# A change to a kernel

A Trainium2 kernel in Tile. Each change is traced through the code before it is run; then its result is given, and at the end why.

## The inputs

From the reference program:

~~~python
kernel_name = 'mk_gnn_preln_d1_gnn_r8_08bc4e'
_drawn_inputs = setup_inputs
def setup_inputs(seed: int=0):
    np.random.seed(seed)
    _w = jnp.asarray
    def _rec_inputs():
        import jax
        import jax.numpy as jnp
        _gk = jax.random.key(seed)
        x = -0.0003713 + 1 * jax.random.normal(jax.random.fold_in(_gk, 1), (12500, 128), jnp.float32)
        _s = jax.random.randint(jax.random.fold_in(_gk, 2), (200000,), 0, 12500, jnp.int32)
        _d = jax.random.randint(jax.random.fold_in(_gk, 3), (200000,), 0, 12500, jnp.int32)
        _loop = jnp.arange(12500, dtype=jnp.int32)
        src = jnp.concatenate([_s, _d, _loop])
        dst = jnp.concatenate([_d, _s, _loop])
        _o = jnp.argsort(dst, stable=True)
        src = src[_o]
        dst = dst[_o]
        edge_attr_48 = -4.21973e-05 + 0.999841 * jax.random.normal(jax.random.fold_in(_gk, 12), (412500, 48), jnp.float32)
        return (x, src, dst, edge_attr_48)
    x, src, dst, edge_attr_48 = _rec_inputs()
    def _L0_gnn_setup():
        import jax, jax.numpy as jnp
        import numpy as np
        N_NODES = 12500
        N_EDGES = 200000
        NODE_DIM = 128
        EDGE_DIM = 48
        GLOBAL_DIM = 64
        N_GRAPHS = 64
        HIDDEN = 256
        key = jax.random.key(seed)
        ks = jax.random.split(key, 9)
        nodes = jax.random.normal(ks[0], (N_NODES, NODE_DIM), dtype=jnp.float32)
        edges = jax.random.normal(ks[1], (N_EDGES, EDGE_DIM), dtype=jnp.float32)
        edge_index = jax.random.randint(ks[2], (2, N_EDGES), 0, N_NODES, dtype=jnp.int64)
        batch = jnp.sort(jax.random.randint(ks[3], (N_NODES,), 0, N_GRAPHS, dtype=jnp.int64))
        graph_globals = jax.random.normal(ks[4], (N_GRAPHS, GLOBAL_DIM), dtype=jnp.float32)
        in_dim = NODE_DIM + EDGE_DIM + GLOBAL_DIM
        s1 = 1.0 / np.sqrt(in_dim)
        s2 = 1.0 / np.sqrt(HIDDEN)
        W1 = jax.random.uniform(ks[5], (in_dim, HIDDEN), minval=-s1, maxval=s1, dtype=jnp.float32)
        b1 = jax.random.uniform(ks[6], (HIDDEN,), minval=-s1, maxval=s1, dtype=jnp.float32)
        W2 = jax.random.uniform(ks[7], (HIDDEN, NODE_DIM), minval=-s2, maxval=s2, dtype=jnp.float32)
        b2 = jax.random.uniform(ks[8], (NODE_DIM,), minval=-s2, maxval=s2, dtype=jnp.float32)
        return {'nodes': nodes, 'edges': edges, 'edge_index': edge_index, 'batch': batch, 'graph_globals': graph_globals, 'W1': W1, 'b1': b1, 'W2': W2, 'b2': b2}
    _L0_gnn_all = _L0_gnn_setup()
    _L0_gnn_in = {k: v for k, v in _L0_gnn_all.items() if k in ('graph_globals', 'W1', 'b1', 'W2', 'b2')}
    del _L0_gnn_all
    return {'x': x, 'src': src, 'dst': dst, 'edge_attr_48': edge_attr_48, 'L0_gnn_graph_globals': _L0_gnn_in['graph_globals'], 'L0_gnn_W1': _L0_gnn_in['W1'], 'L0_gnn_b1': _L0_gnn_in['b1'], 'L0_gnn_W2': _L0_gnn_in['W2'], 'L0_gnn_b2': _L0_gnn_in['b2']}
def setup_inputs(seed=0):
    import zlib
    import numpy as np
    out = dict(_drawn_inputs(seed))
    spreads = {}
    factors = {'L0_gnn_b1': 4.149}
    for name, (base, spread) in spreads.items():
        noise = np.random.default_rng([zlib.crc32(name.encode()), seed]).standard_normal(out[name].shape)
        drawn = base * np.exp(spread * noise) if base else spread * noise
        out[name] = jnp.asarray(drawn.astype(out[name].dtype))
    for name, factor in factors.items():
        out[name] = (out[name] * factor).astype(out[name].dtype)
    return out
~~~

## The kernel

This version passes the check below.

~~~python
from contextlib import ExitStack
import concourse.bass as bass
import concourse.tile as tile
from concourse import mybir
from concourse.bass import ds
from concourse.masks import make_identity
from concourse._compat import with_exitstack
F32 = mybir.dt.float32
I32 = mybir.dt.int32
AF = mybir.ActivationFunctionType
OP = mybir.AluOpType
AX = mybir.AxisListType
DVE = mybir.EngineType.DVE
P = 128
EPS = 1e-5
@with_exitstack
def kernel_body(
    ctx: ExitStack,
    tc: tile.TileContext,
    x: bass.AP,
    dst: bass.AP,
    edge_attr: bass.AP,
    graph_globals: bass.AP,
    W1: bass.AP,
    b1: bass.AP,
    W2: bass.AP,
    b2: bass.AP,
    out: bass.AP,
):
    nc = tc.nc
    N, D = x.shape
    E, DE = edge_attr.shape
    G = graph_globals.shape[1]
    H = W1.shape[1]
    T = 8
    CE = P * T
    CG = 4
    GE = CG * CE
    STEP = N * CE // E
    SL = 8
    W = 48
    WG = STEP * (CG - 1) + W
    WA = 64
    HI = 64
    K2 = HI + DE
    NCH = -(-E // CE)
    NFULL = E // CE
    TAIL = E - NFULL * CE
    NG = -(-E // GE)
    NB = -(-NCH // P)
    NH = H // P
    R = 4
    BN = R * P
    XB = 4
    EARLY = 6
    MARGIN = 64
    GSTEP = CG * STEP
    blocks = []
    n0 = 0
    if N % BN:
        assert (N % BN) % R == 0
        blocks.append((0, N % BN // R))
        n0 = N % BN
    while n0 < N:
        blocks.append((n0, P))
        n0 += BN
    supers = [[j] for j in range(len(blocks)) if blocks[j][1] < P]
    rest = [j for j in range(len(blocks)) if blocks[j][1] == P]
    supers += [rest[i:i + XB] for i in range(0, len(rest), XB)]
    ready = [min(NG - 1, -(-(a + R * m + MARGIN) // GSTEP) - 1) for a, m in blocks]
    const = ctx.enter_context(tc.tile_pool(name="const", bufs=1))
    big = ctx.enter_context(tc.tile_pool(name="big", bufs=1))
    psum = ctx.enter_context(tc.tile_pool(name="ps_agg", bufs=1, space=bass.MemoryType.PSUM))
    rel = big.tile([P, NB * P, T], F32)
    aggT = big.tile([P, N + SL + WG], F32)
    brow = const.tile([1, NB * P], F32)
    lo_i = const.tile([1, NG], I32)
    span = const.tile([P, NB, 2], F32)
    bad = const.tile([1, 1], I32)
    first = const.tile([1, NG], I32)
    with nc.allow_non_contiguous_dma(reason="a hundred numbers, once"):
        nf = E // GE
        nc.sync.dma_start(first[:, :nf], dst[:nf * GE].rearrange("(a g e) -> a g e", a=1, e=GE)[:, :, 0])
        if nf < NG:
            nc.sync.dma_start(first[:, nf:NG], dst[None, nf * GE:nf * GE + 1])
    one = const.tile([1, 1], F32)
    nc.gpsimd.memset(one, 1.0)
    steps = const.tile([1, NG, CG], F32)
    nc.gpsimd.iota(steps, pattern=[[0, NG], [STEP, CG]], base=-SL, channel_multiplier=0,
                   allow_small_or_imprecise_dtypes=True)
    least = const.tile([1, NG], F32)
    nc.gpsimd.iota(least, pattern=[[GSTEP, NG]], base=-MARGIN, channel_multiplier=0,
                   allow_small_or_imprecise_dtypes=True)
    ident = const.tile([P, P], F32)
    make_identity(nc, ident)
    iota = const.tile([P, WA], F32)
    nc.gpsimd.iota(iota, pattern=[[1, WA]], base=0, channel_multiplier=0,
                   allow_small_or_imprecise_dtypes=True)
    eps = const.tile([P, 1], F32)
    nc.gpsimd.memset(eps, EPS)
    nc.gpsimd.memset(aggT, 0.0)
    nc.gpsimd.memset(span, 0.0)
    warm = const.tile([P, 1], F32)
    nc.scalar.activation(warm, eps, AF.Sqrt, bias=eps)
    acc = []
    for i in range(3):
        ps = psum.tile([P, 512], F32, name=f"ps{i}")
        nc.vector.memset(ps, 0.0)
        acc.append(ps)
    lo_f = const.tile([1, NG], F32)
    nc.vector.tensor_scalar(lo_f, first, 0.0, float(N - 1), OP.max, OP.min)
    nc.vector.tensor_copy(lo_i, lo_f)
    nc.vector.tensor_tensor(brow[:, :NG * CG].rearrange("a (g k) -> a g k", k=CG), steps,
                            lo_f[:, :, None].to_broadcast([1, NG, CG]), OP.add)
    w1h = const.tile([D, H], F32)
    w1a = const.tile([P, H], F32)
    w1u = const.tile([G, H], F32)
    w2 = const.tile([P, NH, D], F32)
    b1_sb = const.tile([P, NH], F32)
    u = const.tile([G, 1], F32)
    b2_sb = const.tile([P, D], F32)
    bias = const.tile([P, NH], F32)
    nc.gpsimd.memset(w1a, 0.0)
    def load_weights():
        nc.scalar.dma_start(w1h, W1[0:D])
        nc.scalar.dma_start(w1a[0:DE], W1[D:D + DE])
        nc.scalar.dma_start(w1a[HI:K2], W1[D:D + DE])
        nc.scalar.dma_start(w1u, W1[D + DE:D + DE + G])
        nc.scalar.dma_start(w2, W2.rearrange("(a p) d -> p a d", p=P))
        with nc.allow_non_contiguous_dma(reason="a few hundred numbers, once"):
            nc.scalar.dma_start(b1_sb, b1.rearrange("(a p) -> p a", p=P))
            nc.scalar.dma_start(u, graph_globals[0:1].rearrange("a g -> g a"))
        nc.scalar.dma_start(b2_sb, b2[None, :].to_broadcast([P, D]))
    ep = ctx.enter_context(tc.tile_pool(name="edges", bufs=8))
    ohp = ctx.enter_context(tc.tile_pool(name="oh", bufs=3))
    def load_edges(e, c0, n):
        f = min(n, NFULL - c0)
        if f:
            nc.sync.dma_start(
                e[:, :f], edge_attr[c0 * CE:(c0 + f) * CE].rearrange("(c p t) d -> p c (t d)", p=P, t=T))
        if f < n:
            last = TAIL // T
            nc.gpsimd.memset(e[:, f], 0.0)
            nc.sync.dma_start(
                e[:last, f], edge_attr[NFULL * CE:NFULL * CE + last * T].rearrange("(p t) d -> p (t d)", t=T))
            if TAIL % T:
                nc.sync.dma_start(
                    e[last:last + 1, f, :(TAIL % T) * DE],
                    edge_attr[None, NFULL * CE + last * T:E].rearrange("a t d -> a (t d)"))
    def group(g):
        c0 = g * CG
        n = min(CG, NCH - c0)
        wg = STEP * (n - 1) + W
        e = ep.tile([P, CG, T * DE], F32, name="e")
        load_edges(e, c0, n)
        oh = ohp.tile([P, CG * T, W], F32, name="oh")
        r = rel[:, c0:c0 + n, :].rearrange("p c t -> p (c t)")
        nc.vector.tensor_tensor(
            oh[:, :n * T], iota[:, None, :W].to_broadcast([P, n * T, W]),
            r[:, :, None].to_broadcast([P, n * T, W]), OP.is_equal)
        ps = acc[g % len(acc)]
        for k in range(n):
            for t in range(T):
                h = HI * (t % 2)
                nc.tensor.matmul(
                    ps[h:h + DE, STEP * k:STEP * k + W], e[:, k, t * DE:(t + 1) * DE], oh[:, k * T + t, :],
                    start=(k == 0 and t < 2), stop=(k == n - 1 and t >= T - 2), skip_group_check=True)
        return ps, wg
    def first_node(g):
        _, at = nc.values_load_multi_w_load_instructions(
            lo_i[0:1, g:g + 1], engines=[DVE], min_val=0, max_val=N - 1,
            skip_runtime_bounds_check_because="clamped to 0..N-1 on the chip")
        return at[0]
    def add(g, ps, wg):
        at = first_node(g)
        nc.vector.tensor_tensor(aggT[:K2, ds(at, wg)], aggT[:K2, ds(at, wg)], ps[:K2, :wg], OP.add)
    with tc.tile_pool(name="dst", bufs=2) as dp, tc.tile_pool(
        name="ps_dst", bufs=2, space=bass.MemoryType.PSUM
    ) as ps_dst:
        def load_dst(b):
            rows = min(P, NCH - b * P)
            full = min(P, NFULL - b * P)
            di = dp.tile([P, CE], I32, name="di")
            if full:
                nc.sync.dma_start(
                    di[:full], dst[b * P * CE:(b * P + full) * CE].rearrange("(c e) -> c e", e=CE))
            if full < rows:
                nc.sync.dma_start(di[full:rows, :TAIL], dst[None, E - TAIL:E])
                nc.sync.dma_start(di[full:rows, TAIL:], dst[None, E - (CE - TAIL):E])
            return di, rows
        def spread(b, df, rows):
            dv = df.rearrange("c (p t) -> c t p", t=T)
            for t0 in range(0, T, 4):
                pt = ps_dst.tile([P, 4, P], F32, name="ptd")
                for t in range(4):
                    nc.tensor.transpose(pt[:, t, :rows], dv[:rows, t0 + t, :], ident[:rows, :rows])
                nc.scalar.copy(
                    rel[:, b * P:b * P + rows, t0:t0 + 4].rearrange("p c t -> p t c"),
                    pt[:, :, :rows])
        def read_dst(b):
            di, rows = load_dst(b)
            df = dp.tile([P, CE], F32, name="df")
            pb = ps_dst.tile([P, 1], F32, name="pb", bufs=1)
            nc.tensor.matmul(pb[:rows], brow[:, b * P:b * P + rows], one, start=True, stop=True)
            base = dp.tile([P, 1], F32, name="base")
            nc.vector.tensor_copy(base[:rows], pb[:rows])
            nc.vector.tensor_scalar(df[:rows], di[:rows], base[:rows], None, OP.subtract)
            spread(b, df, rows)
            nc.vector.tensor_reduce(span[:rows, b, 0:1], df[:rows], AX.X, OP.min)
            nc.vector.tensor_reduce(span[:rows, b, 1:2], df[:rows], AX.X, OP.max)
        read_dst(0)
        load_weights()
        waiting = []
        for g in range(EARLY):
            waiting.append((g, *group(g)))
            if len(waiting) > 1:
                add(*waiting.pop(0))
            if g + 1 < NB:
                read_dst(g + 1)
        for w in waiting:
            add(*w)
        worst = const.tile([P, NB, 2], F32)
        nc.vector.tensor_scalar(worst[:, :, 0], span[:, :, 0], -1.0, None, OP.mult)
        nc.vector.tensor_scalar(worst[:, :, 1], span[:, :, 1], float(1 - W), None, OP.add)
        wcol = const.tile([P, 1], F32)
        nc.vector.tensor_reduce(wcol, worst.rearrange("p b s -> p (b s)"), AX.X, OP.max)
        pw = ps_dst.tile([1, P], F32, name="pb", bufs=1)
        nc.tensor.transpose(pw, wcol, ident)
        wrow = const.tile([1, P + NG], F32)
        nc.vector.tensor_copy(wrow[:, :P], pw)
        nc.vector.tensor_tensor(wrow[:, P:], least, lo_f, OP.subtract)
        wmax = const.tile([1, 1], F32)
        nc.vector.tensor_reduce(wmax, wrow, AX.X, OP.max)
        nc.vector.tensor_scalar(bad, wmax, 0.0, 1.0, OP.max, OP.min)
        isbad = nc.values_load(bad[0:1, 0:1], min_val=0, max_val=1,
                               skip_runtime_bounds_check_because="clamped to 0..1 on the chip")
        with tc.If(isbad >= 1):
            with tc.tile_pool(name="any", bufs=1) as ap, tc.tile_pool(
                name="ps_any", bufs=1, space=bass.MemoryType.PSUM
            ) as ps_any:
                lo_row = ap.tile([1, NB * P], I32, name="lo_row")
                hi_row = ap.tile([1, NB * P], I32, name="hi_row")
                nc.gpsimd.memset(aggT, 0.0)
                for b in range(NB):
                    di, rows = load_dst(b)
                    df = dp.tile([P, CE], F32, name="df")
                    nc.vector.tensor_copy(df[:rows], di[:rows])
                    sp = ap.tile([P, 2], F32, name="sp")
                    nc.vector.tensor_reduce(sp[:rows, 0:1], df[:rows], AX.X, OP.min)
                    nc.vector.tensor_reduce(sp[:rows, 1:2], df[:rows], AX.X, OP.max)
                    nc.vector.tensor_scalar(sp[:rows], sp[:rows], 0.0, float(N - 1), OP.max, OP.min)
                    nc.vector.tensor_scalar(df[:rows], df[:rows], sp[:rows, 0:1], None, OP.subtract)
                    for s, row in ((0, lo_row), (1, hi_row)):
                        pr = ps_any.tile([1, P], F32, name="pr")
                        nc.tensor.transpose(pr[:, :rows], sp[:rows, s:s + 1], ident[:rows, :rows])
                        nc.vector.tensor_copy(row[:, b * P:b * P + rows], pr[:, :rows])
                    spread(b, df, rows)
                def windows(e_view, r_view, c):
                    lo, hi = [nc.values_load(row[0:1, c], min_val=0, max_val=N - 1,
                                             skip_runtime_bounds_check_because="clamped to 0..N-1 on the chip")
                              for row in (lo_row, hi_row)]
                    r = ap.tile([P, T], F32, name="r")
                    nc.vector.tensor_scalar(r, r_view, float(WA), None, OP.add)
                    with tc.For_i(lo, hi + 1, WA) as at:
                        at = nc.s_assert_within(at, 0, N - 1, skip_runtime_bounds_check_because="at most hi")
                        nc.vector.tensor_scalar(r, r, float(-WA), None, OP.add)
                        oh = ap.tile([P, T, WA], F32, name="oh2")
                        nc.vector.tensor_tensor(oh, iota[:, None, :].to_broadcast([P, T, WA]),
                                                r[:, :, None].to_broadcast([P, T, WA]), OP.is_equal)
                        ps = ps_any.tile([DE, WA], F32, name="ps2")
                        for t in range(T):
                            nc.tensor.matmul(ps, e_view[:, t * DE:(t + 1) * DE], oh[:, t, :],
                                             start=(t == 0), stop=(t == T - 1))
                        nc.vector.tensor_tensor(aggT[:DE, ds(at + SL, WA)], aggT[:DE, ds(at + SL, WA)], ps, OP.add)
                with tc.For_i(0, NFULL, 1) as c:
                    e = ap.tile([P, T * DE], F32, name="e2")
                    nc.sync.dma_start(e, edge_attr[ds(c * CE, CE)].rearrange("(p t) d -> p (t d)", t=T))
                    windows(e, rel[:, ds(c, 1), :].rearrange("p c t -> p (c t)"), ds(c, 1))
                if TAIL:
                    e = ap.tile([P, 1, T * DE], F32, name="e3")
                    load_edges(e, NFULL, 1)
                    windows(e[:, 0], rel[:, NFULL, :], slice(NFULL, NFULL + 1))
                nc.gpsimd.memset(rel, -1.0)
    xp = ctx.enter_context(tc.tile_pool(name="x", bufs=2))
    mp = ctx.enter_context(tc.tile_pool(name="mlp", bufs=2))
    pst = ctx.enter_context(tc.tile_pool(name="ps_t", bufs=1, space=bass.MemoryType.PSUM))
    psh = ctx.enter_context(tc.tile_pool(name="ps_h", bufs=2, space=bass.MemoryType.PSUM))
    pso = ctx.enter_context(tc.tile_pool(name="ps_o", bufs=2, space=bass.MemoryType.PSUM))
    pb = pso.tile([P, NH], F32, name="po")
    for a in range(NH):
        nc.tensor.matmul(pb[:, a:a + 1], w1u[:, a * P:(a + 1) * P], u, start=True, stop=True)
    nc.vector.tensor_tensor(bias, pb, b1_sb, OP.add)
    xs, scale, shift = {}, {}, {}
    def rows_of(ap, a, m, n):
        return ap[a:a + n * m * R].rearrange("(b p r) d -> p b (r d)", b=n, p=m)
    def load_x(s):
        js = supers[s]
        a, m = blocks[js[0]]
        xt = xp.tile([P, XB, R * D], F32, name="xt")
        k = m - m % 16
        nc.scalar.dma_start(xt[:k, :len(js)], rows_of(x, a, k, len(js)))
        if k < m:
            nc.scalar.dma_start(xt[k:m, :1], rows_of(x, a + k * R, m - k, 1))
        for i, j in enumerate(js):
            xs[j] = xt[:, i].rearrange("p (r d) -> p r d", d=D)
    def normalize(s):
        js = supers[s]
        m = blocks[js[0]][1]
        q = len(js) * R
        st = mp.tile([P, XB * R, 6], F32, name="st")
        mv = mp.tile([P, XB * R, 2], F32, name="mv")
        for i, j in enumerate(js):
            for r in range(R):
                nc.vector.bn_stats(st[:m, i * R + r, :], xs[j][:m, r, :])
                nc.vector.bn_aggr(mv[:m, i * R + r, :], st[:m, i * R + r, :])
        sc = mp.tile([P, XB * R], F32, name="sc")
        sh = mp.tile([P, XB * R], F32, name="sh")
        nc.scalar.activation(sc[:m, :q], mv[:m, :q, 1], AF.Sqrt, bias=eps[:m])
        nc.vector.reciprocal(sc[:m, :q], sc[:m, :q])
        nc.vector.scalar_tensor_tensor(sh[:m, :q], mv[:m, :q, 0], -1.0, sc[:m, :q], OP.mult, OP.mult)
        for i, j in enumerate(js):
            scale[j], shift[j] = sc[:, i * R:(i + 1) * R], sh[:, i * R:(i + 1) * R]
    def mlp(j):
        a0, m = blocks[j]
        n = R * m
        xb = mp.tile([P, R, D], F32, name="xb")
        nc.gpsimd.tensor_tensor(xb[:m], xs[j][:m], b2_sb[:m, None, :].to_broadcast([m, R, D]), OP.add)
        xn = mp.tile([P, R, D], F32, name="xn")
        pt = pst.tile([P, R, P], F32, name="pt")
        for r in range(R):
            nc.scalar.activation(xn[:m, r], xs[j][:m, r], AF.Relu,
                                 bias=shift[j][:m, r:r + 1], scale=scale[j][:m, r:r + 1])
            nc.tensor.transpose(pt[:, r, :m], xn[:m, r], ident[:m, :m])
        hT = mp.tile([P, BN], F32, name="hT")
        nc.scalar.copy(hT[:, :n].rearrange("d (p r) -> d r p", r=R), pt[:, :, :m])
        hid = mp.tile([P, NH, R, P], F32, name="hid")
        for a in range(NH):
            ph = psh.tile([P, BN], F32, name="ph")
            nc.tensor.matmul(ph[:, :n], w1h[:, a * P:(a + 1) * P], hT[:, :n], start=True, stop=False)
            nc.tensor.matmul(ph[:, :n], w1a[:K2, a * P:(a + 1) * P], aggT[:K2, SL + a0:SL + a0 + n],
                             start=False, stop=True)
            nc.scalar.activation(hid[:, a, :, :m], ph[:, :n].rearrange("h (p r) -> h r p", r=R),
                                 AF.Relu, bias=bias[:, a:a + 1])
        po = pso.tile([P, R, D], F32, name="po")
        for r in range(R):
            for a in range(NH):
                nc.tensor.matmul(po[:m, r], hid[:, a, r, :m], w2[:, a], start=(a == 0), stop=(a == NH - 1))
        ot = mp.tile([P, R, D], F32, name="ot")
        nc.vector.tensor_tensor(ot[:m], po[:m], xb[:m], OP.add)
        k = m - m % 16
        od = ot.rearrange("p r d -> p (r d)")
        nc.sync.dma_start(rows_of(out, a0, k, 1), od[:k, None, :])
        if k < m:
            nc.sync.dma_start(rows_of(out, a0 + k * R, m - k, 1), od[k:m, None, :])
    load_x(0)
    load_x(1)
    nextx, nextn, nextm = 2, 0, 0
    waiting = []
    for g in range(EARLY, NG):
        waiting.append((g, *group(g)))
        if len(waiting) > 1:
            add(*waiting.pop(0))
        if nextn < len(supers) and ready[supers[nextn][0]] <= g + 3:
            normalize(nextn)
            nextn += 1
        if nextm < len(blocks) and ready[nextm] <= g - 2:
            mlp(nextm)
            nextm += 1
            if nextx < len(supers) and nextm > supers[nextx - 2][-1]:
                load_x(nextx)
                nextx += 1
    for w in waiting:
        add(*w)
    while nextm < len(blocks):
        mlp(nextm)
        nextm += 1
_INS = ["x", "dst", "edge_attr_48", "L0_gnn_graph_globals", "L0_gnn_W1", "L0_gnn_b1", "L0_gnn_W2", "L0_gnn_b2"]
_OUTS = [((12500, 128), "float32")]
def kernel(**inputs):
    import numpy as _np
    import concourse.bacc as _bacc
    import concourse.tile as _tile
    from concourse import mybir as _mybir
    from concourse.bass_utils import run_bass_kernel_spmd as _run
    nc = _bacc.Bacc("TRN2", target_bir_lowering=False, num_devices=1)
    arrays, args = {}, []
    for name in _INS:
        a = _np.ascontiguousarray(inputs[name])
        arrays[f"in_{name}_dram"] = a
        args.append(nc.dram_tensor(f"in_{name}_dram", a.shape, _mybir.dt.from_np(a.dtype), kind="ExternalInput").ap())
    for i, (shape, dtype) in enumerate(_OUTS):
        dt = _mybir.dt.from_np(_np.dtype(dtype))
        args.append(nc.dram_tensor(f"out_{i}_dram", shape, dt, kind="ExternalOutput").ap())
    with _tile.TileContext(nc) as tc:
        kernel_body(tc, *args)
    r = _run(nc, [arrays], core_ids=[0])
    got = tuple(r.results[0][f"out_{i}_dram"] for i in range(len(_OUTS)))
    return got[0]
~~~

## The check

Each version is built for the chip and then run in the instruction-level simulator with its race detector on. The run must end, and the outputs must be finite and agree with the reference within bounds. A version can fail by a data race, a semaphore race, a deadlock, NaN or inf, wrong values, a read of memory that it has not written, or a refusal by the build. The simulator fills memory that was never written with NaN and refuses most reads of bytes that still belong to an earlier tile. Tile gives a tile its slot at its first write; tiles of one tag take their slots in the order in which the code first writes them, while other ready work may be reordered; a deadlock over slots is found when the kernel is built.

## Change 1, to the kernel above

~~~diff
--- before.py
+++ after.py
@@ -32,14 +32,16 @@
     E, DE = edge_attr.shape
     G = graph_globals.shape[1]
     H = W1.shape[1]
-    T = 8
+    T = 6
     CE = P * T
-    CG = 4
+    CG = 6
     GE = CG * CE
-    STEP = N * CE // E
-    SL = 8
-    W = 48
-    WG = STEP * (CG - 1) + W
+    SL = 6
+    W = 36
+    MID = (W - 1) / 2
+    OFF = [round(N * CE / E * (k - CG / 2)) - SL for k in range(CG)]
+    PAD = -OFF[0]
+    WG = OFF[-1] - OFF[0] + W
     WA = 64
     HI = 64
     K2 = HI + DE
@@ -52,9 +54,12 @@
     R = 4
     BN = R * P
     XB = 4
-    EARLY = 6
-    MARGIN = 64
-    GSTEP = CG * STEP
+    XBUFS = 3
+    PF = 8
+    EARLY = NB + 2
+    LAG = 2
+    GSTEP = N * GE / E
+    LEAST = int(-OFF[0] - SL - 64)
     blocks = []
     n0 = 0
     if N % BN:
@@ -67,72 +72,20 @@
     supers = [[j] for j in range(len(blocks)) if blocks[j][1] < P]
     rest = [j for j in range(len(blocks)) if blocks[j][1] == P]
     supers += [rest[i:i + XB] for i in range(0, len(rest), XB)]
-    ready = [min(NG - 1, -(-(a + R * m + MARGIN) // GSTEP) - 1) for a, m in blocks]
+    super_of = {j: s for s, js in enumerate(supers) for j in js}
+    ready = [min(NG - 1, int(-(-(a + R * m + PAD + 1 - LEAST) // GSTEP)) - 1) for a, m in blocks]
+    ctx.enter_context(tc.manual_schedule())
     const = ctx.enter_context(tc.tile_pool(name="const", bufs=1))
     big = ctx.enter_context(tc.tile_pool(name="big", bufs=1))
     psum = ctx.enter_context(tc.tile_pool(name="ps_agg", bufs=1, space=bass.MemoryType.PSUM))
+    ep = ctx.enter_context(tc.tile_pool(name="edges", bufs=PF))
+    ohp = ctx.enter_context(tc.tile_pool(name="oh", bufs=3))
     rel = big.tile([P, NB * P, T], F32)
-    aggT = big.tile([P, N + SL + WG], F32)
+    aggT = big.tile([P, N + PAD + P], F32)
     brow = const.tile([1, NB * P], F32)
     lo_i = const.tile([1, NG], I32)
-    span = const.tile([P, NB, 2], F32)
+    span = const.tile([P, NB], F32)
     bad = const.tile([1, 1], I32)
-    first = const.tile([1, NG], I32)
-    with nc.allow_non_contiguous_dma(reason="a hundred numbers, once"):
-        nf = E // GE
-        nc.sync.dma_start(first[:, :nf], dst[:nf * GE].rearrange("(a g e) -> a g e", a=1, e=GE)[:, :, 0])
-        if nf < NG:
-            nc.sync.dma_start(first[:, nf:NG], dst[None, nf * GE:nf * GE + 1])
-    one = const.tile([1, 1], F32)
-    nc.gpsimd.memset(one, 1.0)
-    steps = const.tile([1, NG, CG], F32)
-    nc.gpsimd.iota(steps, pattern=[[0, NG], [STEP, CG]], base=-SL, channel_multiplier=0,
-                   allow_small_or_imprecise_dtypes=True)
-    least = const.tile([1, NG], F32)
-    nc.gpsimd.iota(least, pattern=[[GSTEP, NG]], base=-MARGIN, channel_multiplier=0,
-                   allow_small_or_imprecise_dtypes=True)
-    ident = const.tile([P, P], F32)
-    make_identity(nc, ident)
-    iota = const.tile([P, WA], F32)
-    nc.gpsimd.iota(iota, pattern=[[1, WA]], base=0, channel_multiplier=0,
-                   allow_small_or_imprecise_dtypes=True)
-    eps = const.tile([P, 1], F32)
-    nc.gpsimd.memset(eps, EPS)
-    nc.gpsimd.memset(aggT, 0.0)
-    nc.gpsimd.memset(span, 0.0)
-    warm = const.tile([P, 1], F32)
-    nc.scalar.activation(warm, eps, AF.Sqrt, bias=eps)
-    acc = []
-    for i in range(3):
-        ps = psum.tile([P, 512], F32, name=f"ps{i}")
-        nc.vector.memset(ps, 0.0)
-        acc.append(ps)
-    lo_f = const.tile([1, NG], F32)
-    nc.vector.tensor_scalar(lo_f, first, 0.0, float(N - 1), OP.max, OP.min)
-    nc.vector.tensor_copy(lo_i, lo_f)
-    nc.vector.tensor_tensor(brow[:, :NG * CG].rearrange("a (g k) -> a g k", k=CG), steps,
-                            lo_f[:, :, None].to_broadcast([1, NG, CG]), OP.add)
-    w1h = const.tile([D, H], F32)
-    w1a = const.tile([P, H], F32)
-    w1u = const.tile([G, H], F32)
-    w2 = const.tile([P, NH, D], F32)
-    b1_sb = const.tile([P, NH], F32)
-    u = const.tile([G, 1], F32)
-    b2_sb = const.tile([P, D], F32)
-    bias = const.tile([P, NH], F32)
-    nc.gpsimd.memset(w1a, 0.0)
-    def load_weights():
-        nc.scalar.dma_start(w1h, W1[0:D])
-        nc.scalar.dma_start(w1a[0:DE], W1[D:D + DE])
-        nc.scalar.dma_start(w1a[HI:K2], W1[D:D + DE])
-        nc.scalar.dma_start(w1u, W1[D + DE:D + DE + G])
-        nc.scalar.dma_start(w2, W2.rearrange("(a p) d -> p a d", p=P))
-        with nc.allow_non_contiguous_dma(reason="a few hundred numbers, once"):
-            nc.scalar.dma_start(b1_sb, b1.rearrange("(a p) -> p a", p=P))
-            nc.scalar.dma_start(u, graph_globals[0:1].rearrange("a g -> g a"))
-        nc.scalar.dma_start(b2_sb, b2[None, :].to_broadcast([P, D]))
-    ep = ctx.enter_context(tc.tile_pool(name="edges", bufs=8))
-    ohp = ctx.enter_context(tc.tile_pool(name="oh", bufs=3))
     def load_edges(e, c0, n):
         f = min(n, NFULL - c0)
         if f:
@@ -147,100 +100,163 @@
                 nc.sync.dma_start(
                     e[last:last + 1, f, :(TAIL % T) * DE],
                     edge_attr[None, NFULL * CE + last * T:E].rearrange("a t d -> a (t d)"))
-    def group(g):
-        c0 = g * CG
-        n = min(CG, NCH - c0)
-        wg = STEP * (n - 1) + W
-        e = ep.tile([P, CG, T * DE], F32, name="e")
-        load_edges(e, c0, n)
-        oh = ohp.tile([P, CG * T, W], F32, name="oh")
-        r = rel[:, c0:c0 + n, :].rearrange("p c t -> p (c t)")
-        nc.vector.tensor_tensor(
-            oh[:, :n * T], iota[:, None, :W].to_broadcast([P, n * T, W]),
-            r[:, :, None].to_broadcast([P, n * T, W]), OP.is_equal)
-        ps = acc[g % len(acc)]
+    chunks = [min(CG, NCH - g * CG) for g in range(NG)]
+    edges, hots = {}, {}
+    def load_group(g):
+        if g < NG:
+            edges[g] = ep.tile([P, CG, T * DE], F32, name="e")
+            load_edges(edges[g], g * CG, chunks[g])
+    def onehot(g):
+        if g < NG:
+            n = chunks[g] * T
+            oh = ohp.tile([P, CG * T, W], F32, name="oh")
+            r = rel[:, g * CG:g * CG + chunks[g], :].rearrange("p c t -> p (c t)")
+            nc.vector.tensor_tensor(oh[:, :n], iota[:, None, :].to_broadcast([P, n, W]),
+                                    r[:, :, None].to_broadcast([P, n, W]), OP.is_equal)
+            hots[g] = oh
+    def contract(g):
+        n, e, oh, ps = chunks[g], edges.pop(g), hots.pop(g), acc[g % len(acc)]
         for k in range(n):
+            o = OFF[k] - OFF[0]
             for t in range(T):
                 h = HI * (t % 2)
                 nc.tensor.matmul(
-                    ps[h:h + DE, STEP * k:STEP * k + W], e[:, k, t * DE:(t + 1) * DE], oh[:, k * T + t, :],
+                    ps[h:h + DE, o:o + W], e[:, k, t * DE:(t + 1) * DE], oh[:, k * T + t, :],
                     start=(k == 0 and t < 2), stop=(k == n - 1 and t >= T - 2), skip_group_check=True)
-        return ps, wg
-    def first_node(g):
+    def add(g):
+        wg = OFF[chunks[g] - 1] - OFF[0] + W
         _, at = nc.values_load_multi_w_load_instructions(
             lo_i[0:1, g:g + 1], engines=[DVE], min_val=0, max_val=N - 1,
             skip_runtime_bounds_check_because="clamped to 0..N-1 on the chip")
-        return at[0]
-    def add(g, ps, wg):
-        at = first_node(g)
-        nc.vector.tensor_tensor(aggT[:K2, ds(at, wg)], aggT[:K2, ds(at, wg)], ps[:K2, :wg], OP.add)
-    with tc.tile_pool(name="dst", bufs=2) as dp, tc.tile_pool(
-        name="ps_dst", bufs=2, space=bass.MemoryType.PSUM
-    ) as ps_dst:
-        def load_dst(b):
-            rows = min(P, NCH - b * P)
-            full = min(P, NFULL - b * P)
-            di = dp.tile([P, CE], I32, name="di")
-            if full:
-                nc.sync.dma_start(
-                    di[:full], dst[b * P * CE:(b * P + full) * CE].rearrange("(c e) -> c e", e=CE))
-            if full < rows:
-                nc.sync.dma_start(di[full:rows, :TAIL], dst[None, E - TAIL:E])
-                nc.sync.dma_start(di[full:rows, TAIL:], dst[None, E - (CE - TAIL):E])
-            return di, rows
-        def spread(b, df, rows):
-            dv = df.rearrange("c (p t) -> c t p", t=T)
-            for t0 in range(0, T, 4):
-                pt = ps_dst.tile([P, 4, P], F32, name="ptd")
-                for t in range(4):
-                    nc.tensor.transpose(pt[:, t, :rows], dv[:rows, t0 + t, :], ident[:rows, :rows])
-                nc.scalar.copy(
-                    rel[:, b * P:b * P + rows, t0:t0 + 4].rearrange("p c t -> p t c"),
-                    pt[:, :, :rows])
-        def read_dst(b):
-            di, rows = load_dst(b)
-            df = dp.tile([P, CE], F32, name="df")
-            pb = ps_dst.tile([P, 1], F32, name="pb", bufs=1)
-            nc.tensor.matmul(pb[:rows], brow[:, b * P:b * P + rows], one, start=True, stop=True)
-            base = dp.tile([P, 1], F32, name="base")
-            nc.vector.tensor_copy(base[:rows], pb[:rows])
-            nc.vector.tensor_scalar(df[:rows], di[:rows], base[:rows], None, OP.subtract)
-            spread(b, df, rows)
-            nc.vector.tensor_reduce(span[:rows, b, 0:1], df[:rows], AX.X, OP.min)
-            nc.vector.tensor_reduce(span[:rows, b, 1:2], df[:rows], AX.X, OP.max)
-        read_dst(0)
-        load_weights()
-        waiting = []
-        for g in range(EARLY):
-            waiting.append((g, *group(g)))
-            if len(waiting) > 1:
-                add(*waiting.pop(0))
-            if g + 1 < NB:
-                read_dst(g + 1)
-        for w in waiting:
-            add(*w)
-        worst = const.tile([P, NB, 2], F32)
-        nc.vector.tensor_scalar(worst[:, :, 0], span[:, :, 0], -1.0, None, OP.mult)
-        nc.vector.tensor_scalar(worst[:, :, 1], span[:, :, 1], float(1 - W), None, OP.add)
+        to = aggT[:K2, ds(at[0], wg)]
+        nc.vector.tensor_tensor(to, to, acc[g % len(acc)][:K2, :wg], OP.add)
+    dp_ctx, ps_ctx = ExitStack(), ExitStack()
+    dp = dp_ctx.enter_context(tc.tile_pool(name="dst", bufs=2))
+    ps_dst = ps_ctx.enter_context(tc.tile_pool(name="ps_dst", bufs=2, space=bass.MemoryType.PSUM))
+    def load_dst(b):
+        rows = min(P, NCH - b * P)
+        full = min(P, NFULL - b * P)
+        di = dp.tile([P, CE], I32, name="di", bufs=3)
+        if full:
+            nc.sync.dma_start(
+                di[:full], dst[b * P * CE:(b * P + full) * CE].rearrange("(c e) -> c e", e=CE))
+        if full < rows:
+            nc.sync.dma_start(di[full:rows, :TAIL], dst[None, E - TAIL:E])
+            nc.sync.dma_start(di[full:rows, TAIL:], dst[None, E - (CE - TAIL):E])
+        return di, rows
+    def spread(b, df, rows):
+        dv = df.rearrange("c (p t) -> c t p", t=T)
+        for t0 in range(0, T, 3):
+            pt = ps_dst.tile([P, 3, P], F32, name="ptd")
+            for t in range(3):
+                nc.tensor.transpose(pt[:, t, :rows], dv[:rows, t0 + t, :], ident[:rows, :rows])
+            nc.scalar.copy(
+                rel[:, b * P:b * P + rows, t0:t0 + 3].rearrange("p c t -> p t c"),
+                pt[:, :, :rows])
+    def read_dst(b, di, rows):
+        df = dp.tile([P, CE], F32, name="df")
+        pb = ps_dst.tile([P, 1], F32, name="pb", bufs=1)
+        nc.tensor.matmul(pb[:rows], brow[:, b * P:b * P + rows], one, start=True, stop=True)
+        nc.vector.tensor_scalar(df[:rows], di[:rows], pb[:rows], None, OP.subtract)
+        spread(b, df, rows)
+        return df
+    def check_dst(b, df, rows):
+        nc.vector.tensor_reduce(span[:rows, b:b + 1], df[:rows], AX.X, OP.max, apply_absolute_value=True)
+    first = const.tile([1, NG], I32)
+    mids = [min(g * GE + GE // 2, E - 1) for g in range(NG)]
+    nf = sum(m == g * GE + GE // 2 for g, m in enumerate(mids))
+    with nc.allow_non_contiguous_dma(reason="a hundred numbers, once"):
+        h = min(nf, E // GE)
+        nc.sync.dma_start(first[:, :h], dst[:h * GE].rearrange("(a g e) -> a g e", a=1, e=GE)[:, :, GE // 2])
+        for g in range(h, NG):
+            nc.sync.dma_start(first[:, g:g + 1], dst[None, mids[g]:mids[g] + 1])
+    dis = {0: load_dst(0)}
+    load_group(0)
+    dis[1] = load_dst(1)
+    load_group(1)
+    dis[2] = load_dst(2)
+    for g in range(2, PF):
+        load_group(g)
+    one = const.tile([1, 1], F32)
+    nc.gpsimd.memset(one, 1.0)
+    steps = const.tile([1, NG, CG], F32)
+    for k in range(CG):
+        nc.gpsimd.memset(steps[:, :, k], OFF[k] + MID)
+    ident = const.tile([P, P], F32)
+    make_identity(nc, ident)
+    iota = const.tile([P, W], F32)
+    nc.gpsimd.iota(iota, pattern=[[1, W]], base=0, channel_multiplier=0,
+                   allow_small_or_imprecise_dtypes=True)
+    eps = const.tile([P, 1], F32)
+    nc.gpsimd.memset(eps, EPS)
+    zero = const.tile([P, 1], F32)
+    nc.gpsimd.memset(zero, 0.0)
+    least = const.tile([1, NG], F32)
+    nc.gpsimd.iota(least, pattern=[[1, NG]], base=0, channel_multiplier=0,
+                   allow_small_or_imprecise_dtypes=True)
+    nc.gpsimd.memset(span, 0.0)
+    lo_f = const.tile([1, NG], F32)
+    nc.vector.tensor_scalar(lo_f, first, 0.0, float(N - 1), OP.max, OP.min)
+    nc.vector.tensor_tensor(brow[:, :NG * CG].rearrange("a (g k) -> a g k", k=CG), steps,
+                            lo_f[:, :, None].to_broadcast([1, NG, CG]), OP.add)
+    nc.vector.tensor_copy(lo_i, lo_f)
+    nc.vector.tensor_scalar(iota, iota, -MID, None, OP.add)
+    df0 = read_dst(0, *dis[0])
+    acc = []
+    for i in range(3):
+        ps = psum.tile([P, 512], F32, name=f"ps{i}")
+        nc.vector.memset(ps, 0.0)
+        acc.append(ps)
+    w1h = const.tile([D, H], F32)
+    w1a = const.tile([P, H], F32)
+    w1u = const.tile([G, H], F32)
+    w2 = const.tile([P, NH, D], F32)
+    b1_sb = const.tile([P, NH], F32)
+    u = const.tile([G, 1], F32)
+    b2_sb = const.tile([P, D], F32)
+    bias = const.tile([P, NH], F32)
+    nc.vector.memset(w1a, 0.0)
+    NC = aggT.shape[1]
+    cuts = [0, 1024] + [1024 + (NC - 1024) * i // (NB - 1) for i in range(1, NB)]
+    def clear(i):
+        a, b = cuts[i], cuts[i + 1]
+        nc.scalar.copy(aggT[:, a:b], zero.to_broadcast([P, b - a]))
+    clear(0)
+    warm = const.tile([P, 1], F32)
+    nc.scalar.activation(warm, eps, AF.Sqrt, bias=eps)
+    nc.scalar.dma_start(w1h, W1[0:D])
+    nc.scalar.dma_start(w1a[0:DE], W1[D:D + DE])
+    nc.scalar.dma_start(w1a[HI:K2], W1[D:D + DE])
+    nc.scalar.dma_start(w1u, W1[D + DE:D + DE + G])
+    nc.scalar.dma_start(w2, W2.rearrange("(a p) d -> p a d", p=P))
+    with nc.allow_non_contiguous_dma(reason="a few hundred numbers, once"):
+        nc.scalar.dma_start(b1_sb, b1.rearrange("(a p) -> p a", p=P))
+        nc.scalar.dma_start(u, graph_globals[0:1].rearrange("a g -> g a"))
+    nc.scalar.dma_start(b2_sb, b2[None, :].to_broadcast([P, D]))
+    def decide():
         wcol = const.tile([P, 1], F32)
-        nc.vector.tensor_reduce(wcol, worst.rearrange("p b s -> p (b s)"), AX.X, OP.max)
+        nc.vector.tensor_reduce(wcol, span, AX.X, OP.max)
         pw = ps_dst.tile([1, P], F32, name="pb", bufs=1)
         nc.tensor.transpose(pw, wcol, ident)
         wrow = const.tile([1, P + NG], F32)
-        nc.vector.tensor_copy(wrow[:, :P], pw)
+        nc.vector.tensor_scalar(wrow[:, :P], pw, -MID, None, OP.add)
+        nc.vector.tensor_scalar(least, least, GSTEP, float(LEAST), OP.mult, OP.add)
         nc.vector.tensor_tensor(wrow[:, P:], least, lo_f, OP.subtract)
         wmax = const.tile([1, 1], F32)
         nc.vector.tensor_reduce(wmax, wrow, AX.X, OP.max)
         nc.vector.tensor_scalar(bad, wmax, 0.0, 1.0, OP.max, OP.min)
-        isbad = nc.values_load(bad[0:1, 0:1], min_val=0, max_val=1,
-                               skip_runtime_bounds_check_because="clamped to 0..1 on the chip")
+    def any_order(isbad, oh_next):
         with tc.If(isbad >= 1):
             with tc.tile_pool(name="any", bufs=1) as ap, tc.tile_pool(
                 name="ps_any", bufs=1, space=bass.MemoryType.PSUM
             ) as ps_any:
                 lo_row = ap.tile([1, NB * P], I32, name="lo_row")
                 hi_row = ap.tile([1, NB * P], I32, name="hi_row")
+                iota_a = ap.tile([P, WA], F32, name="iota_a")
+                nc.gpsimd.iota(iota_a, pattern=[[1, WA]], base=0, channel_multiplier=0,
+                               allow_small_or_imprecise_dtypes=True)
                 nc.gpsimd.memset(aggT, 0.0)
+                nc.gpsimd.memset(oh_next, 0.0)
                 for b in range(NB):
                     di, rows = load_dst(b)
                     df = dp.tile([P, CE], F32, name="df")
@@ -265,13 +281,14 @@
                         at = nc.s_assert_within(at, 0, N - 1, skip_runtime_bounds_check_because="at most hi")
                         nc.vector.tensor_scalar(r, r, float(-WA), None, OP.add)
                         oh = ap.tile([P, T, WA], F32, name="oh2")
-                        nc.vector.tensor_tensor(oh, iota[:, None, :].to_broadcast([P, T, WA]),
+                        nc.vector.tensor_tensor(oh, iota_a[:, None, :].to_broadcast([P, T, WA]),
                                                 r[:, :, None].to_broadcast([P, T, WA]), OP.is_equal)
                         ps = ps_any.tile([DE, WA], F32, name="ps2")
                         for t in range(T):
                             nc.tensor.matmul(ps, e_view[:, t * DE:(t + 1) * DE], oh[:, t, :],
                                              start=(t == 0), stop=(t == T - 1))
-                        nc.vector.tensor_tensor(aggT[:DE, ds(at + SL, WA)], aggT[:DE, ds(at + SL, WA)], ps, OP.add)
+                        to = aggT[:DE, ds(at + PAD, WA)]
+                        nc.vector.tensor_tensor(to, to, ps, OP.add)
                 with tc.For_i(0, NFULL, 1) as c:
                     e = ap.tile([P, T * DE], F32, name="e2")
                     nc.sync.dma_start(e, edge_attr[ds(c * CE, CE)].rearrange("(p t) d -> p (t d)", t=T))
@@ -280,20 +297,47 @@
                     e = ap.tile([P, 1, T * DE], F32, name="e3")
                     load_edges(e, NFULL, 1)
                     windows(e[:, 0], rel[:, NFULL, :], slice(NFULL, NFULL + 1))
-                nc.gpsimd.memset(rel, -1.0)
-    xp = ctx.enter_context(tc.tile_pool(name="x", bufs=2))
+                nc.gpsimd.memset(rel, 1000.0)
+    onehot(0)
+    dfs = {}
+    for g in range(EARLY):
+        if g + 1 < NB:
+            if g + 1 not in dis:
+                dis[g + 1] = load_dst(g + 1)
+            dfs[g + 1] = read_dst(g + 1, *dis[g + 1])
+            clear(g + 1)
+        onehot(g + 1)
+        contract(g)
+        load_group(g + PF)
+        if g:
+            add(g - 1)
+        if g == 0:
+            check_dst(0, df0, dis[0][1])
+        if g + 1 < NB:
+            check_dst(g + 1, dfs[g + 1], dis[g + 1][1])
+        if g == NB - 1:
+            decide()
+            pb = ps_dst.tile([P, NH], F32, name="pb", bufs=1)
+            for a in range(NH):
+                nc.tensor.matmul(pb[:, a:a + 1], w1u[:, a * P:(a + 1) * P], u, start=True, stop=True)
+            nc.vector.tensor_tensor(bias, pb, b1_sb, OP.add)
+    add(EARLY - 1)
+    isbad = nc.values_load(bad[0:1, 0:1], min_val=0, max_val=1,
+                           skip_runtime_bounds_check_because="clamped to 0..1 on the chip")
+    any_order(isbad, hots[EARLY])
+    ps_ctx.close()
+    dp_ctx.close()
+    xp = ctx.enter_context(tc.tile_pool(name="x", bufs=XBUFS))
     mp = ctx.enter_context(tc.tile_pool(name="mlp", bufs=2))
     pst = ctx.enter_context(tc.tile_pool(name="ps_t", bufs=1, space=bass.MemoryType.PSUM))
     psh = ctx.enter_context(tc.tile_pool(name="ps_h", bufs=2, space=bass.MemoryType.PSUM))
     pso = ctx.enter_context(tc.tile_pool(name="ps_o", bufs=2, space=bass.MemoryType.PSUM))
-    pb = pso.tile([P, NH], F32, name="po")
-    for a in range(NH):
-        nc.tensor.matmul(pb[:, a:a + 1], w1u[:, a * P:(a + 1) * P], u, start=True, stop=True)
-    nc.vector.tensor_tensor(bias, pb, b1_sb, OP.add)
-    xs, scale, shift = {}, {}, {}
+    xs, scale, shift, xns, xbs, hTs, hids, pos = {}, {}, {}, {}, {}, {}, {}, {}
     def rows_of(ap, a, m, n):
         return ap[a:a + n * m * R].rearrange("(b p r) d -> p b (r d)", b=n, p=m)
     def load_x(s):
+        if s >= len(supers):
+            return
         js = supers[s]
         a, m = blocks[js[0]]
         xt = xp.tile([P, XB, R * D], F32, name="xt")
@@ -303,77 +347,135 @@
             nc.scalar.dma_start(xt[k:m, :1], rows_of(x, a + k * R, m - k, 1))
         for i, j in enumerate(js):
             xs[j] = xt[:, i].rearrange("p (r d) -> p r d", d=D)
-    def normalize(s):
+    def statistics(s):
         js = supers[s]
         m = blocks[js[0]][1]
         q = len(js) * R
-        st = mp.tile([P, XB * R, 6], F32, name="st")
-        mv = mp.tile([P, XB * R, 2], F32, name="mv")
+        st = mp.tile([P, XB * R, 6], F32, name="st", bufs=1)
         for i, j in enumerate(js):
             for r in range(R):
                 nc.vector.bn_stats(st[:m, i * R + r, :], xs[j][:m, r, :])
-                nc.vector.bn_aggr(mv[:m, i * R + r, :], st[:m, i * R + r, :])
+        me, qe, mo, qo = [st[:m, :q, i] for i in (1, 2, 4, 5)]
+        su = mp.tile([P, XB * R], F32, name="su", bufs=1)
+        di = mp.tile([P, XB * R], F32, name="df2", bufs=1)
+        va = mp.tile([P, XB * R], F32, name="va", bufs=1)
         sc = mp.tile([P, XB * R], F32, name="sc")
         sh = mp.tile([P, XB * R], F32, name="sh")
-        nc.scalar.activation(sc[:m, :q], mv[:m, :q, 1], AF.Sqrt, bias=eps[:m])
+        nc.vector.tensor_tensor(di[:m, :q], me, mo, OP.subtract)
+        nc.vector.tensor_tensor(va[:m, :q], qe, qo, OP.add)
+        nc.vector.tensor_tensor(su[:m, :q], me, mo, OP.add)
+        nc.vector.tensor_tensor(di[:m, :q], di[:m, :q], di[:m, :q], OP.mult)
+        nc.vector.scalar_tensor_tensor(va[:m, :q], di[:m, :q], D / 4.0, va[:m, :q], OP.mult, OP.add)
+        nc.scalar.activation(sc[:m, :q], va[:m, :q], AF.Sqrt, bias=eps[:m], scale=1.0 / D)
         nc.vector.reciprocal(sc[:m, :q], sc[:m, :q])
-        nc.vector.scalar_tensor_tensor(sh[:m, :q], mv[:m, :q, 0], -1.0, sc[:m, :q], OP.mult, OP.mult)
+        nc.vector.scalar_tensor_tensor(sh[:m, :q], su[:m, :q], -0.5, sc[:m, :q], OP.mult, OP.mult)
         for i, j in enumerate(js):
             scale[j], shift[j] = sc[:, i * R:(i + 1) * R], sh[:, i * R:(i + 1) * R]
-    def mlp(j):
-        a0, m = blocks[j]
-        n = R * m
-        xb = mp.tile([P, R, D], F32, name="xb")
-        nc.gpsimd.tensor_tensor(xb[:m], xs[j][:m], b2_sb[:m, None, :].to_broadcast([m, R, D]), OP.add)
+    def normalize(j):
+        m = blocks[j][1]
         xn = mp.tile([P, R, D], F32, name="xn")
-        pt = pst.tile([P, R, P], F32, name="pt")
         for r in range(R):
             nc.scalar.activation(xn[:m, r], xs[j][:m, r], AF.Relu,
                                  bias=shift[j][:m, r:r + 1], scale=scale[j][:m, r:r + 1])
+        xb = mp.tile([P, R, D], F32, name="xb")
+        nc.vector.tensor_tensor(xb[:m], xs[j][:m], b2_sb[:m, None, :].to_broadcast([m, R, D]), OP.add)
+        xns[j], xbs[j] = xn, xb
+    def transpose(j):
+        m = blocks[j][1]
+        pt = pst.tile([P, R, P], F32, name="pt")
+        xn = xns.pop(j)
+        for r in range(R):
             nc.tensor.transpose(pt[:, r, :m], xn[:m, r], ident[:m, :m])
-        hT = mp.tile([P, BN], F32, name="hT")
-        nc.scalar.copy(hT[:, :n].rearrange("d (p r) -> d r p", r=R), pt[:, :, :m])
-        hid = mp.tile([P, NH, R, P], F32, name="hid")
-        for a in range(NH):
-            ph = psh.tile([P, BN], F32, name="ph")
-            nc.tensor.matmul(ph[:, :n], w1h[:, a * P:(a + 1) * P], hT[:, :n], start=True, stop=False)
-            nc.tensor.matmul(ph[:, :n], w1a[:K2, a * P:(a + 1) * P], aggT[:K2, SL + a0:SL + a0 + n],
-                             start=False, stop=True)
-            nc.scalar.activation(hid[:, a, :, :m], ph[:, :n].rearrange("h (p r) -> h r p", r=R),
-                                 AF.Relu, bias=bias[:, a:a + 1])
+        hT = mp.tile([P, P, R], F32, name="hT")
+        nc.scalar.copy(hT[:, :m], pt[:, :, :m].rearrange("d r p -> d p r"))
+        hTs[j] = hT.rearrange("d p r -> d (p r)")
+    def hidden(j, a):
+        a0, m = blocks[j]
+        n = R * m
+        if a == 0:
+            hids[j] = mp.tile([P, NH, R, P], F32, name="hid")
+        ph = psh.tile([P, BN], F32, name="ph")
+        nc.tensor.matmul(ph[:, :n], w1h[:, a * P:(a + 1) * P], hTs[j][:, :n], start=True, stop=False)
+        nc.tensor.matmul(ph[:, :n], w1a[:K2, a * P:(a + 1) * P], aggT[:K2, PAD + a0:PAD + a0 + n],
+                         start=False, stop=True)
+        nc.scalar.activation(hids[j][:, a, :, :m], ph[:, :n].rearrange("h (p r) -> h r p", r=R),
+                             AF.Relu, bias=bias[:, a:a + 1])
+    def output(j):
+        m = blocks[j][1]
         po = pso.tile([P, R, D], F32, name="po")
         for r in range(R):
             for a in range(NH):
-                nc.tensor.matmul(po[:m, r], hid[:, a, r, :m], w2[:, a], start=(a == 0), stop=(a == NH - 1))
+                nc.tensor.matmul(po[:m, r], hids[j][:, a, r, :m], w2[:, a], start=(a == 0), stop=(a == NH - 1))
+        pos[j] = po
+    def store(j):
+        a0, m = blocks[j]
         ot = mp.tile([P, R, D], F32, name="ot")
-        nc.vector.tensor_tensor(ot[:m], po[:m], xb[:m], OP.add)
+        nc.vector.tensor_tensor(ot[:m], pos.pop(j)[:m], xbs.pop(j)[:m], OP.add)
         k = m - m % 16
         od = ot.rearrange("p r d -> p (r d)")
         nc.sync.dma_start(rows_of(out, a0, k, 1), od[:k, None, :])
         if k < m:
             nc.sync.dma_start(rows_of(out, a0 + k * R, m - k, 1), od[k:m, None, :])
-    load_x(0)
-    load_x(1)
-    nextx, nextn, nextm = 2, 0, 0
-    waiting = []
-    for g in range(EARLY, NG):
-        waiting.append((g, *group(g)))
-        if len(waiting) > 1:
-            add(*waiting.pop(0))
-        if nextn < len(supers) and ready[supers[nextn][0]] <= g + 3:
-            normalize(nextn)
-            nextn += 1
-        if nextm < len(blocks) and ready[nextm] <= g - 2:
-            mlp(nextm)
-            nextm += 1
-            if nextx < len(supers) and nextm > supers[nextx - 2][-1]:
-                load_x(nextx)
-                nextx += 1
-    for w in waiting:
-        add(*w)
-    while nextm < len(blocks):
-        mlp(nextm)
-        nextm += 1
+    pieces = []
+    for j in range(len(blocks)):
+        part = blocks[j][1] / P
+        if j == 0:
+            pieces.append((0.4, 0, lambda j=j: transpose(j)))
+        pieces.append((1.8 * part, ready[j] + LAG, lambda j=j: hidden(j, 0)))
+        pieces.append((1.8 * part, ready[j] + LAG, lambda j=j: hidden(j, 1)))
+        if j + 1 < len(blocks):
+            pieces.append((0.5, 0, lambda j=j: transpose(j + 1)))
+        pieces.append((1.8 * part, ready[j] + LAG, lambda j=j: output(j)))
+    total = sum(p[0] for p in pieces)
+    rate = total / (NG - EARLY - LAG)
+    for s in range(XBUFS):
+        load_x(s)
+    seen = -1
+    prepared = 0
+    late = []
+    def prepare(upto):
+        nonlocal prepared, seen
+        while prepared <= min(upto, len(blocks) - 1):
+            s = super_of[prepared]
+            if s > seen:
+                statistics(s)
+                seen = s
+            normalize(prepared)
+            if prepared == supers[s][-1]:
+                load_x(s + XBUFS)
+            prepared += 1
+    done = 0.0
+    nextp = 0
+    prepare(0)
+    begun = -1
+    for g in range(EARLY, NG + LAG):
+        if g < NG:
+            onehot(g + 1)
+            contract(g)
+            load_group(g + PF)
+        if EARLY <= g - 1 < NG:
+            add(g - 1)
+        for j in late:
+            store(j)
+        late = []
+        budget = (g - EARLY + 1) * rate if g < NG - 1 else total
+        while nextp < len(pieces) and done < budget and (pieces[nextp][1] <= g or g >= NG):
+            cost, _, run = pieces[nextp]
+            run()
+            done += cost
+            nextp += 1
+            if len(pos):
+                late += [j for j in pos if j not in late]
+            begun = max([begun, *hTs])
+            prepare(begun + 1)
+    while nextp < len(pieces):
+        pieces[nextp][2]()
+        nextp += 1
+        for j in list(pos):
+            store(j)
+            late = [i for i in late if i != j]
+    for j in late:
+        store(j)
 _INS = ["x", "dst", "edge_attr_48", "L0_gnn_graph_globals", "L0_gnn_W1", "L0_gnn_b1", "L0_gnn_W2", "L0_gnn_b2"]
 _OUTS = [((12500, 128), "float32")]
 def kernel(**inputs):
~~~

### Trace

1. The diff, in order.
   - Constants: T 6, CG 6, W 36, list OFF, PAD, MID, PF 8, EARLY NB+2, LAG 2; new `ready`, `tc.manual_schedule()`.
   - Pools: edges and oh open earlier; `aggT` is N+PAD+P wide, `span` is [P, NB].
   - `group` splits into `load_group`, `onehot`, `contract`; `add` takes only g.
   - dst path: "di" with bufs=3, ptd [P,3,P], the PSUM scalar `pb` read directly, one absolute maximum.
   - Setup: middle-edge `first`, half-integer iota, `aggT` cleared in pieces by ScalarE.
   - `decide`, `any_order` (own `iota_a`, clears `oh_next`, rel 1000), new early loop, bias through tag "pb".
   - Tail: `statistics` without bn_aggr, `normalize`, `transpose`, `hidden`, `output`, `store`, and a list of pieces with budgets.

2. Numbers. CE=768, GE=4608, NCH=538, NFULL=537, TAIL=84, NG=90, NB=5, EARLY=7. N*CE/E=23.27, so OFF=[-76,-53,-29,-6,17,41], PAD=76, WG=153, MID=17.5. `aggT` has 12704 columns. The largest dynamic end is 12499+153=12652, which is inside.

3. Do window and column agree? Chunk k covers nodes lo+OFF[k] onward. Its PSUM offset is OFF[k]-OFF[0], added at column lo, so the column is node+76. `hidden` reads from `PAD + a0`. `brow` is lo+OFF[k]+17.5 and iota is shifted by -17.5, and half-integers are exact. These agree.

4. PSUM flags. k=0, t=0 writes partitions 0-47 and t=1 writes 64-111, each with start. As the Trainium skill's PSUM page states, this clears the whole bank on those quadrants. Offsets step by 23 or 24 with width 36, so every column of wg is written. Rows 48-63 hold the memset zero. Three acc banks, two ptd and one pb make 6; ps_any adds 2, giving 8. Later the count is 3+1+2+2=8. ptd takes 1536 B. All fit.

5. SBUF. rel 15360, aggT 50816, edges 55296 and oh 15552 make 137024; const is about 12800. The x pool takes 24576 and mlp about 25400, for about 199800 B in all. The usable space is about 208 KiB, so it fits by more than 5 KiB.

6. First reads. `brow` has 540 columns written, and b=4 reads 512..537. cuts has 6 entries, and clear(0..4) covers all columns. add(0) touches columns near 70-223, inside the first 1024, and add(6) ends near 1060, after clear(1). The weights, w1a and u are written before g=4. `acc` is filled before contract(0). Nothing is unwritten.

7. Tail chunk. g=89 has 4 chunks; chunk 537 has 84 edges on 14 partitions, and the rest is memset to zero. Its dst row is filled by `di[full:rows, TAIL:]` with the last 684 edges. These span about 20.7 nodes, down to about 12479. lo for g=89 is dst[412416], about 12497, so base is about 12508.5 and the pad gives |df| near 29.5. Since `check_dst` takes the maximum over df[:rows], 29.5-17.5 is positive and `bad` becomes 1. The earlier code padded with only 172 edges.
   Does the forced branch give wrong values? It clears aggT and oh_next, rebuilds rel from each chunk's minimum, adds at `at + PAD`, and ends with rel=1000. Later one-hots are then all zero. hots[7] is zeroed, and groups 0-6 were added before the clear. The sums come out right, only slowly.

8. Statistics. With 64 even and 64 odd elements, the sum of squares is qe+qo+(me-mo)^2*32, and D/4=32. scale=1/D and shift=-0.5*(me+mo)*sc are right, provided fields 2 and 5 are count times variance. The Trainium skill does not say; the field order is taken as meant.

9. Slots in the early phase, in code order. Edges: 8 tiles, with load_group(g+8) after contract(g). oh: two live of three. di: di3 is loaded at g=2, after read_dst(0) has used di0. df: df2 is written at g=1, after check_dst(0) at g=0. pb is serial. None of these waits on later code.

10. Slots in the mlp pool (bufs=2), tag "xb". The writer is in `normalize(j)`: `nc.vector.tensor_tensor(xb[:m], xs[j][:m], ...)`. The only reader is `store(j)`: `nc.vector.tensor_tensor(ot[:m], pos.pop(j)[:m], xbs.pop(j)[:m], OP.add)`. How many are live?
   - `prepare(0)` writes xb0.
   - Piece 0, transpose(0): begun=0, and `prepare(begun + 1)` runs normalize(1), writing xb1. Both slots are taken.
   - hidden(0,0) and hidden(0,1): begun stays 0, so nothing is prepared.
   - The next piece is transpose(1), placed before output(0) in `pieces`. hTs gains key 1, begun=1, and prepare(2) runs normalize(2), whose xb2 is the third tile.
   - output(0) is the following piece, and store(0) comes after it through `late`.
   So xb2's first write needs the slot of xb0, and xb0 is released only by store(0), later in the code.

11. Can a budget or another order close this? The budget only stops between pieces; prepare runs in the same trip as transpose(1), and the list order is fixed. `late` cannot hold 0 before output(0). The override bufs=1 is given to st, su, df2 and va; xb has no override. xn is safe: xn0 is consumed by transpose(0) before xn2. hT has one live, since hidden(0,1), the last reader of hT0, comes before transpose(1). xt slots reload only after their last normalize.

12. Does program order hold? Both the xb2 write and store(0) are VectorE instructions, and that queue is strict FIFO. If `tc.manual_schedule()` keeps the written order, the xb2 write waits for store(0), which sits behind it on the same queue, which is a cycle. A scheduler free to move ready work could place store(0) ahead. The body of manual_schedule is not printed; its name and the code's hand-laid order point to the first reading.

13. Remaining places. At most one or two `output` calls occur between stores, within two po banks. For the last block, ready is 89 and its pieces run at g=90 after add(89), so aggT is complete. `lo_i` loads and the closing order of ps_ctx and dp_ctx match the uses.

14. Weighing. The tail pad forces the slow branch but keeps the values. The tag "xb" needs three slots and has two, from block 2 on, whatever the data. This is met when the kernel is built. The forecast is a slot deadlock, with doubt only over how strictly the manual schedule holds the order.

Verdict before the run: it deadlocks (chance of passing: 27 in 100).

### Result

The version deadlocked.

~~~text
DeadlockException: Deadlock detected!
Tile xb_1038 (needed by I-1039, InstTensorTensor from kernel.py::381) is waiting for a slot of tag 'xb' (without tag= or offset=, a tile's tag is its name) of pool 'mlp' (bufs=2); all of that tag's slots are held by xb_885, xb_971.
If the tiles on a line above must be live at the same time, raise bufs= for their tag or give some of them another tag.
  line 496, in kernel: with _tile.TileContext(nc) as tc:
~~~

## Trying a fix

Step 10 names this fault, and step 12 the reading of the order that makes it real. The held tiles xb_885 and xb_971 match its first two, and xb_1038, needed by I-1039, matches the third, against bufs=2 of pool 'mlp'. Tag 'xb' has to get a third slot.

~~~diff
--- before.py
+++ after.py
@@ -378,5 +378,5 @@
             nc.scalar.activation(xn[:m, r], xs[j][:m, r], AF.Relu,
                                  bias=shift[j][:m, r:r + 1], scale=scale[j][:m, r:r + 1])
-        xb = mp.tile([P, R, D], F32, name="xb")
+        xb = mp.tile([P, R, D], F32, name="xb", bufs=3)
         nc.vector.tensor_tensor(xb[:m], xs[j][:m], b2_sb[:m, None, :].to_broadcast([m, R, D]), OP.add)
         xns[j], xbs[j] = xn, xb
~~~

Three slots hold blocks j, j+1 and j+2. A fourth would need output(j) and transpose(j+2) in one trip; the `ready` gates and the budget keep them apart, even at the end. The slot adds 2048 B to about 199800 B, within about 208 KiB. Tags xn, hT, hid and po stay within two. The main risk left is the forced slow branch of step 7, which the deadlock hid, then the field order of bn_stats. Chance of passing: 77 in 100.

The patched version passed the check.

The run confirms that a third slot for `xb` suffices for the build and that values stay within bounds; the patched version was not run on a chip. The patch cures the fault for the check, silences nothing, and keeps the whole change with its order of pieces. It gives up only 2048 B per partition. The printed code shows no other tag that needs the same mend. Whether the slow branch ran is not shown.

## Why change 1 failed

The deciding rule comes from Tile's slot allocation: a tag has `bufs` slots, and a tile takes one at its first write, so a tile whose last reader stands later in a kept order still holds its slot. Before the change, `mlp(j)` wrote `xb` and read it into `ot` within one call, so two slots were ample.

On a chip. The build stops while the instructions are being ordered, so no program exists and nothing reaches a chip.

The trace in hindsight. Steps 10 and 12 decided it and hold: step 10 counted the live `xb` tiles piece by piece, and step 12 asked whether the written order is kept.

Step 12 rested on the unprinted body of `tc.manual_schedule()`. The result settles that the scheduler did not move `store(0)` ahead of the third `xb` write.

Step 8 took the order of the `bn_stats` fields as meant; the pass of the patched version supports that reading, since it keeps the same arithmetic. Step 7's claim that the tail padding forces the slow branch follows from the printed code and the sorted `dst`, though no message shows which path ran. If the branch ran, the pass also bears out that its values are right. No second fault showed.

To carry over. When one function is split into software-pipelined stages under a manual schedule, count for each tag the tiles written before the oldest one's last reader in the code order, including tiles that skip several stages, and compare that with `bufs`.
